# A change to a kernel

A Trainium2 kernel in Tile. Each change is traced through the code before it is run; then its result is given, and at the end why.

## The inputs

From the reference program:

~~~python
kernel_name = 'mk_seq_preln_d1_jaxref_r4_021d00'
~~~

The reference program's inputs, by name, type and shape:

~~~text
L0_attn_x: float32 [4, 2048, 256]
L0_attn_w_qkv: float32 [768, 256]
L0_attn_b_qkv: float32 [768]
L0_attn_w_o: float32 [256, 256]
L0_attn_b_o: float32 [256]
L0_ffn_w_gate: float32 [8, 256]
L0_ffn_w1: float32 [8, 256, 128]
L0_ffn_w2: float32 [8, 128, 256]
L0_ffn_w3: float32 [8, 256, 128]
L0_ffn_sw1: float32 [256, 256]
L0_ffn_sw2: float32 [256, 256]
L0_ffn_sw3: float32 [256, 256]
L0_ffn_expert_bias: float32 [8]
~~~

## The kernel

This version passes the check below.

~~~python
from contextlib import ExitStack
from collections import deque
import numpy as np
import concourse.bass as bass
import concourse.tile as tile
from concourse import mybir
F32 = mybir.dt.float32
F32R = mybir.dt.float32r
BF16 = mybir.dt.bfloat16
AF = mybir.ActivationFunctionType
ALU = mybir.AluOpType
AX = mybir.AxisListType
PSUM = bass.MemoryType.PSUM
DRAM = bass.MemoryType.DRAM
P = 128
D = 256
H = 16
C = 16
E = 8
HID = 128
QC = 512
TQ = QC // P
VW = 4 * (C + 1) + 15
EPS = 1e-5
SCALE = 1.0 / 16.0
BIG = 3e38
PACE = 0.55
CHAIN = 1
LWAIT = 1
PAT = ("S M1 X S M1 A M1 L X M1",)
def const_array(rows):
    cols, at, parts = {}, 0, []
    def put(name, a):
        nonlocal at
        a = np.broadcast_to(np.asarray(a, np.float32), (P, np.shape(a)[-1]))
        cols[name] = (at, at + a.shape[1])
        parts.append(a)
        at += a.shape[1]
    i = np.arange(P)
    put("ident", np.eye(P))
    put("ones", np.ones((P, P)))
    e = np.arange(E)
    put("tri8", (e[None, :] < e[:, None]).astype(np.float32).reshape(1, -1))
    g = np.arange(4)
    put("tri4", (g[None, :] < g[:, None]).astype(np.float32).reshape(1, -1))
    nt = rows // P
    put("rows", (2 * (np.arange(nt)[None, :, None] * P + i[:, None, None]) + np.arange(2)[None, None, :]).reshape(P, -1))
    return np.ascontiguousarray(np.concatenate(parts, 1)), cols
def pad_array(L):
    pad = np.zeros((32, L), np.float32)
    pad[15] = 1.0
    return pad
def body(tc, B, L, cols, x, wqkv, bqk, bst, bv, wo, bo, wg, w1, w2, w3, sw1, sw2, sw3, ebias, cst, pad, out):
    nc = tc.nc
    V, S, G, T = nc.vector, nc.scalar, nc.gpsimd, nc.tensor
    nchunk = B * L // QC
    NT = B * L // P
    NK = L // P
    NKC = L // QC
    NPER = L // QC
    MXS = 2 * 4 * 2 * NKC // NK
    ctx = ExitStack()
    pool = lambda name, bufs=1, space=None: ctx.enter_context(
        tc.tile_pool(name=name, bufs=bufs, **({"space": space} if space else {})))
    cp = pool("const")
    sb = pool("sb")
    ps_st = pool("ps_st", 2, PSUM)
    ps_av = pool("ps_av", 1, PSUM)
    ps_m = pool("ps_m", 3, PSUM)
    dr = pool("dr", 1, DRAM)
    r2 = lambda a: a.rearrange("p a b -> p (a b)")
    def mtile(name):
        return ps_m.tile([P, 512], F32, tag="m", name=name)
    NOSYNC = mybir.DependencyInfo(mybir.DependencyClass.NoSync, mybir.DependencyReason.DATA)
    chain = [None]
    def core(ins):
        if CHAIN and chain[0] is not None:
            tc.add_manual_dep(ins.ins, chain[0], NOSYNC, reason="order")
        chain[0] = ins.ins.name
    def rows(t, c):
        return t[c * QC:(c + 1) * QC, :].rearrange("(t p) d -> p t d", p=P)
    def xtile(name):
        return sb.tile([P, TQ, D], F32, tag="x", name=name, bufs=3)
    def f4(name, dt=F32):
        return sb.tile([P, 2, QC], dt, tag="f4", name=name, bufs=3)
    def hl(name):
        return [sb.tile([P, 2, QC], F32R, tag="hl", name=f"{name}{q}", bufs=4) for q in "hl"]
    xin = {}
    def load_x(ch):
        xin[ch] = xtile(f"x_{ch}")
        nc.sync.dma_start(xin[ch], rows(x, ch))
    load_x(0)
    cs = cp.tile([P, cst.shape[1]], F32, tag="cs", name="cs")
    nc.scalar.dma_start(cs, cst)
    K = {n: cs[:, a:b] for n, (a, b) in cols.items()}
    ident = K["ident"]
    def weight(name, src, early=False):
        n = src.shape[1]
        tmp = sb.tile([P, 2, n], F32, tag="et" if early else "sth", name=f"wt_{name}", bufs=6 if early else 2)
        (nc.scalar if early else nc.sync).dma_start(tmp, src.rearrange("(t p) n -> p t n", p=P))
        h, l = [cp.tile([P, 2, n], F32R, tag=f"{name}{q}", name=f"{name}{q}") for q in "hl"]
        S.copy(r2(h), r2(tmp))
        V.tensor_tensor(r2(l), r2(tmp), r2(h).bitcast(F32), ALU.subtract)
        return h, l
    b_qk = cp.tile([P, 4], F32, tag="b_qk", name="b_qk")
    nc.scalar.dma_start(b_qk, bqk)
    w_k = weight("w_k", wqkv[:, 256:512], True)
    w_q = weight("w_q", wqkv[:, 0:256], True)
    b_st = cp.tile([P, 6], F32, tag="b_st", name="b_st")
    nc.scalar.dma_start(b_st, bst)
    w_v = weight("w_v", wqkv[:, 512:768], True)
    def small(name, src, shape):
        t = cp.tile(shape, F32, tag=name, name=name)
        nc.scalar.dma_start(t, src)
        return t
    def mm3(o, lhs, rhs, lsl, rsl):
        k = 0
        for t in range(2):
            for a, b in ((0, 0), (0, 1), (1, 0)):
                T.matmul(o, lhs[a][:, t, lsl], rhs[b][:, t, rsl], start=k == 0, stop=k == 5)
                k += 1
    kst = [cp.tile([P, L], F32R, tag=f"kst{i}", name=f"kst{i}") for i in range(4)]
    qst = [cp.tile([P, QC], F32R, tag=f"qst{i}", name=f"qst{i}") for i in range(6)]
    kd = [dr.tile([H, 64, L], F32, tag=f"kd{i}", name=f"kd{i}") for i in range(2)]
    qd = [dr.tile([H, 64, L], F32, tag=f"qd{i}", name=f"qd{i}") for i in range(2)]
    vd = [dr.tile([P, 4, NK, VW], F32, tag=f"vd{i}", name=f"vd{i}") for i in range(2)]
    ad = [dr.tile([H, 32, L], F32, tag=f"ad{i}", name=f"ad{i}") for i in range(2)]
    resd = dr.tile([B * L, D], F32, tag="resd", name="resd")
    nhalf = cp.tile([P, TQ], F32, tag="nhalf", name="nhalf")
    V.memset(nhalf, -0.5)
    def fill_rows(t, r0, h0, h1, tok=slice(0, L)):
        src = pad[r0:r0 + 16, tok]
        nc.sync.dma_start(t[h0:h1, 48:64, tok], src.unsqueeze(0).broadcast_to([h1 - h0, 16, src.shape[1]]))
    def layernorm(X, Y, name):
        st = sb.tile([P, TQ, 6], F32, tag="bnst", name=f"st_{name}", bufs=2)
        mv = sb.tile([P, TQ, 2], F32, tag="bnmv", name=f"mv_{name}", bufs=2)
        rs = sb.tile([P, 2, TQ], F32, tag="bnrs", name=f"rs_{name}", bufs=2)
        for i in range(TQ):
            V.bn_stats(st[:, i, :], X[:, i, :])
            V.bn_aggr(mv[:, i, :], st[:, i, :])
            yield
        V.tensor_scalar(rs[:, 0, :], mv[:, :, 1], EPS, None, ALU.add)
        G.tensor_tensor(rs[:, 0, :], rs[:, 0, :], nhalf, ALU.pow)
        yield
        V.scalar_tensor_tensor(rs[:, 1, :], mv[:, :, 0], -1.0, rs[:, 0, :], ALU.mult, ALU.mult)
        yield
        for i in range(TQ):
            S.activation(Y[:, i, :], X[:, i, :], AF.Identity, scale=rs[:, 0, i:i + 1], bias=rs[:, 1, i:i + 1])
            if i % 2:
                yield
    def to_channels(src, name, keep=None, alloc=None, fast=False):
        f = keep if keep is not None or fast else f4(f"f_{name}")
        h, l = hl(f"t_{name}")
        for c in range(2):
            pt = (alloc or mtile)(f"pt_{name}{c}")
            for i in range(TQ):
                T.transpose(pt[:, i * P:(i + 1) * P], src[:, i, c * P:(c + 1) * P], ident)
            if fast:
                S.copy(h[:, c, :], pt)
                V.tensor_tensor(l[:, c, :], pt, h[:, c, :].bitcast(F32), ALU.subtract)
                if keep is not None:
                    S.copy(f[:, c, :], pt)
            else:
                S.copy(f[:, c, :], pt)
                S.copy(h[:, c, :], f[:, c, :])
                G.tensor_tensor(l[:, c, :], f[:, c, :], h[:, c, :].bitcast(F32), ALU.subtract)
            yield
        return h, l
    mark = {}
    def wait(n):
        for _ in range(n):
            yield
    xTs = {}
    def qk_proj(b, c, m, alloc=None, fast=False):
        n = f"{b}_{c}_{m}"
        xT = xTs[b, c]
        w = w_k if m >= 2 else w_q
        tok = slice(c * QC, (c + 1) * QC)
        pp = (alloc or mtile)(f"pp_{n}")
        mm3(pp, w, xT, slice((m % 2) * P, (m % 2 + 1) * P), slice(0, QC))
        hi = sb.tile([P, QC], F32R, tag="hi", name=f"hi_{n}", bufs=2)
        lo = sb.tile([P, QC], F32R, tag="lo", name=f"lo_{n}", bufs=2)
        if fast:
            S.activation(hi, pp, AF.Identity, bias=b_qk[:, m:m + 1])
            V.scalar_tensor_tensor(lo, pp, b_qk[:, m:m + 1], hi.bitcast(F32), ALU.add, ALU.subtract)
        else:
            f = sb.tile([P, QC], F32, tag="qkf", name=f"qkf_{n}", bufs=2)
            S.activation(f, pp, AF.Identity, bias=b_qk[:, m:m + 1])
            S.copy(hi, f)
            mark["G"] = G.tensor_tensor(lo, f, hi.bitcast(F32), ALU.subtract).ins
        h0 = 8 * (m % 2)
        dst = (kd if m >= 2 else qd)[b % 2]
        for r, src in enumerate((hi, hi, lo) if m >= 2 else (hi, lo, hi)):
            nc.sync.dma_start(dst[h0:h0 + 8, 16 * r:16 * r + 16, tok], src.bitcast(F32))
    def v_proj(b, c, half, alloc=None):
        n = f"{b}_{c}_{half}"
        xT = xTs[b, c]
        pv = (alloc or mtile)(f"pv_{n}")
        for j in range(2):
            i = 2 * half + j
            mm3(pv[:, j * D:(j + 1) * D], xT, w_v, slice(i * P, (i + 1) * P), slice(0, D))
        vt = sb.tile([P, 4, 2, VW], F32, tag="vt", name=f"vt_{n}", bufs=2)
        G.memset(vt, 1.0)
        for j in range(2):
            S.copy(vt[:, :, j, 0:68].rearrange("p g (h c) -> p g h c", c=17)[:, :, :, 0:16],
                   pv[:, j * D:(j + 1) * D].rearrange("p (g h c) -> p g h c", g=4, c=16))
        k0 = c * TQ + 2 * half
        nc.sync.dma_start(vd[b % 2][:, :, k0:k0 + 2, :], vt)
    xls = {}
    def norm(b, c):
        n = f"{b}_{c}"
        xls[b, c] = sb.tile([P, TQ, D], F32, tag="xn", name=f"xl_{n}", bufs=2)
        yield from layernorm(xin[b * NPER + c], xls[b, c], f"a{n}")
    def turn(b, c, alloc=None, fast=False):
        xTs[b, c] = yield from to_channels(xls[b, c], f"x{b}_{c}", alloc=alloc, fast=fast)
    def residual(b, c):
        ch = b * NPER + c
        X, xl = xin.pop(ch), xls.pop((b, c))
        for i in range(TQ):
            G.tensor_tensor(X[:, i, :], X[:, i, :], xl[:, i, :], ALU.add)
            G.tensor_tensor(X[:, i, :], X[:, i, :], b_o, ALU.add)
            yield
        nc.sync.dma_start(rows(resd, ch), X)
    def qkv(b, c):
        load_x(b * NPER + c)
        yield
        yield from norm(b, c)
        yield from turn(b, c)
        yield
        for m in (2, 3, 0, 1):
            qk_proj(b, c, m)
            yield
        for half in range(2):
            v_proj(b, c, half)
            yield
        yield from residual(b, c)
        del xTs[b, c]
    oh = cp.tile([P, NT, 2, E], BF16, tag="oh", name="oh")
    wgt = cp.tile([P, NT, 2], F32, tag="wgt", name="wgt")
    def route(ch, x2T):
        n = f"{ch}"
        r = lambda nm, shape, dt=F32: sb.tile(shape, dt, tag="r_" + nm, name=f"{nm}_{n}", bufs=1)
        lgT = mtile(f"lgT_{n}")
        for t in range(2):
            for i in range(TQ):
                T.matmul(lgT[32 * i:32 * i + 32, 0:P], w_g[:, t, :], x2T[:, t, i * P:(i + 1) * P],
                         start=t == 0, stop=t == 1, tile_position=(0, 32 * i))
        lgs = r("lgs", [P, P])
        S.copy(lgs, lgT[:, 0:P])
        yield
        lg = mtile(f"lg_{n}")
        T.transpose(lg[:, 0:P], lgs, ident)
        l3 = lg[:, 0:P].rearrange("p (t e) -> p t e", e=32)[:, :, 0:E]
        b3 = lambda a, w=E: a.unsqueeze(2).broadcast_to([P, TQ, w])
        mx = r("mx", [P, TQ])
        V.tensor_reduce(mx, l3, AX.X, ALU.max)
        sc = r("sc", [P, TQ, E])
        V.tensor_tensor(sc, l3, b3(mx), ALU.subtract)
        S.activation(sc, sc, AF.Exp)
        yield
        sm = r("sm", [P, TQ])
        V.tensor_reduce(sm, sc, AX.X, ALU.add)
        V.reciprocal(sm, sm)
        V.tensor_tensor(sc, sc, b3(sm), ALU.mult)
        sel = r("sel", [P, TQ, E])
        V.tensor_tensor(sel, sc, e_b.unsqueeze(1).broadcast_to([P, TQ, E]), ALU.add)
        gs = r("gs", [P, TQ, 4])
        s4 = sel.rearrange("p t (g k) -> p t g k", k=2)
        V.tensor_tensor(gs, s4[:, :, :, 0], s4[:, :, :, 1], ALU.add)
        yield
        def rank(val, w, tri, nm):
            gt = r("gt" + nm, [P, TQ, w, w])
            eq = r("eq" + nm, [P, TQ, w, w])
            rk = r("rk" + nm, [P, TQ, w])
            a = val.unsqueeze(2).broadcast_to([P, TQ, w, w])
            o = val.unsqueeze(3).broadcast_to([P, TQ, w, w])
            V.tensor_tensor(gt, a, o, ALU.is_gt)
            V.tensor_tensor(eq, a, o, ALU.is_equal)
            V.tensor_tensor(eq, eq, tri.rearrange("p (a b) -> p a b", a=w).unsqueeze(1).broadcast_to([P, TQ, w, w]), ALU.mult)
            yield
            V.tensor_tensor(gt, gt, eq, ALU.add)
            V.tensor_reduce(rk, gt, AX.X, ALU.add)
            return rk
        rg = yield from rank(gs, 4, K["tri4"], "4")
        kp = r("kp", [P, TQ, 4])
        V.tensor_scalar(kp, rg, 1.5, None, ALU.is_lt)
        k8 = r("k8", [P, TQ, 4, 2])
        V.tensor_tensor(k8, s4, kp.unsqueeze(3).broadcast_to([P, TQ, 4, 2]), ALU.mult)
        kn = r("kn", [P, TQ, 4])
        V.tensor_scalar(kn, kp, -1.0, BIG, ALU.add, ALU.mult)
        V.tensor_tensor(k8, k8, kn.unsqueeze(3).broadcast_to([P, TQ, 4, 2]), ALU.add)
        yield
        rk = yield from rank(k8.rearrange("p t g k -> p t (g k)"), E, K["tri8"], "8")
        yield
        tsl = slice(ch * TQ, (ch + 1) * TQ)
        tm = r("tm", [P, TQ, 2, E])
        for j in range(2):
            V.tensor_scalar(oh[:, tsl, j, :], rk, float(j), None, ALU.is_equal)
        V.tensor_tensor(tm, oh[:, tsl], sc.unsqueeze(2).broadcast_to([P, TQ, 2, E]), ALU.mult)
        V.tensor_reduce(wgt[:, tsl, :], tm, AX.X, ALU.add)
        yield
    ah = cp.tile([P, 2, HID], F32R, tag="ah", name="ah")
    al = cp.tile([P, 2, HID], F32R, tag="al", name="al")
    abT = cp.tile([P, E, 8], F32, tag="abT", name="abT")
    acc8 = cp.tile([8, D], F32, tag="acc8", name="acc8")
    x8 = cp.tile([P, 2, 8], F32, tag="x8", name="x8")
    def tables():
        with tc.issue_after(mark["G"]):
            G.memset(ah.bitcast(F32), 0.0)
            G.memset(al.bitcast(F32), 0.0)
        aT = sb.tile([P, 2, E, 8], F32, tag="aT8", name="aT8", bufs=1)
        bT = sb.tile([P, E, 8], F32, tag="bT8", name="bT8", bufs=1)
        wes = {}
        def load(e):
            wes[e] = sb.tile([P, 2, 2, HID], F32, tag="sth", name=f"we_{e}", bufs=2)
            for q in range(2):
                nc.sync.dma_start(wes[e][:, q], (w1, w3)[q][e].rearrange("(t p) n -> p t n", p=P))
        load(0)
        for e in range(E):
            if e + 1 < E:
                load(e + 1)
            yield from wait(3)
            pa = mtile(f"ta{e}")
            for q in range(2):
                for t in range(2):
                    T.matmul(pa[:, 8 * q:8 * q + 8], wes[e][:, q, t, :], x8[:, t, :], start=t == 0, stop=t == 1)
            S.copy(aT[:, 0, e, :], pa[:, 0:8])
            S.copy(bT[:, e, :], pa[:, 8:16])
        yield
        G.tensor_copy(aT[:, 1], aT[:, 0])
        G.tensor_tensor(abT, bT, aT[:, 0], ALU.mult)
        yield from wait(2)
        pt = mtile("tb")
        T.transpose(pt[:, 0:P], aT.rearrange("p d e j -> p (d e j)"), ident)
        for d in range(2):
            r0 = 64 * d
            S.copy(ah[r0:r0 + 64, d, :], pt[r0:r0 + 64, 0:P])
            V.tensor_tensor(al[r0:r0 + 64, d, :], pt[r0:r0 + 64, 0:P], ah[r0:r0 + 64, d, :].bitcast(F32), ALU.subtract)
        yield
    def moe():
        r = lambda nm, shape, dt=F32: sb.tile(shape, dt, tag="m_" + nm, name=f"m_{nm}", bufs=1)
        big = lambda nm, shape: sb.tile(shape, F32, tag="x", name=f"m_{nm}", bufs=3)
        cs_ = r("cs", [P, E])
        V.tensor_reduce(cs_, oh.rearrange("p t s e -> p e (t s)"), AX.X, ALU.add)
        pc = mtile("m_pc")
        T.matmul(pc[:, 0:E], K["ones"], cs_, start=True, stop=True)
        st = r("st", [P, 2, E + 1])
        G.memset(st, 0.0)
        V.tensor_copy(st[:, 0, 1:E + 1], pc[:, 0:E])
        cur = 0
        for d in (1, 2, 4):
            o, c = st[:, 1 - cur], st[:, cur]
            V.tensor_copy(o[:, 0:d + 1], c[:, 0:d + 1])
            V.tensor_tensor(o[:, d + 1:], c[:, d + 1:], c[:, 1:E + 1 - d], ALU.add)
            cur = 1 - cur
        cum = st[:, cur]
        NR = 2 * NT
        of = oh.rearrange("p t s e -> p (t s) e")
        wf = wgt.rearrange("p t s -> p (t s)")
        wsq = r("wsq", [P, NR])
        G.tensor_tensor(wsq, wf, wf, ALU.mult)
        oj = big("oj", [P, NR, E])
        G.tensor_tensor(oj, of, wsq.unsqueeze(2).broadcast_to([P, NR, E]), ALU.mult)
        ge = sb.tile([P, NR, E + 1], F32, tag="vst", name="m_ge", bufs=2)
        V.tensor_tensor(ge, K["rows"].unsqueeze(2).broadcast_to([P, NR, E + 1]),
                        cum.unsqueeze(1).broadcast_to([P, NR, E + 1]), ALU.is_ge)
        oe = big("oe", [P, NR, E])
        V.tensor_tensor(oe, ge[:, :, 0:E], ge[:, :, 1:E + 1], ALU.subtract)
        w_2 = [sb.tile([P, 4, D], F32, tag="x1", name=f"m_w2{h}", bufs=2) for h in range(2)]
        for h in range(2):
            nc.sync.dma_start(w_2[h], w2[4 * h:4 * h + 4].rearrange("e p n -> p e n"))
        yield
        pg = ps_av.tile([P, QC], F32, tag="av", name="pg")
        GR = 8
        NG = NR // GR
        ows, oTs, ths = {}, {}, {}
        def pick(g):
            sl = slice(g * GR, (g + 1) * GR)
            ob = sb.tile([P, GR, E, 8], BF16, tag="vt", name=f"ob_{g}", bufs=2)
            ow = ows[g] = sb.tile([P, GR, E, 8], F32, tag=("qkf", "lo")[g % 2], name=f"ow_{g}", bufs=2)
            ee = oe[:, sl, :].unsqueeze(3).broadcast_to([P, GR, E, 8])
            V.tensor_tensor(ob, ee, of[:, sl, :].unsqueeze(2).broadcast_to([P, GR, E, 8]), ALU.mult)
            G.tensor_tensor(ow, ee, oj[:, sl, :].unsqueeze(2).broadcast_to([P, GR, E, 8]), ALU.mult)
            pt = mtile(f"mo_{g}")
            obf = ob.rearrange("p r e j -> p (r e j)")
            for q in range(GR // 2):
                T.matmul(pt[:, q * P:(q + 1) * P], obf[:, q * P:(q + 1) * P], identb, start=True, stop=True)
            oT = oTs[g] = sb.tile([P, GR // 2, P], F32R, tag="hi", name=f"oT_{g}", bufs=2)
            V.tensor_copy(r2(oT), pt)
        def hidden(g):
            oT = oTs.pop(g)
            pu = ps_st.tile([P, 2, QC], F32, tag="st", name=f"mu_{g}")
            for q in range(4):
                for h, a in enumerate((ah, al)):
                    T.matmul(pu[:, q // 2, (q % 2) * 256:(q % 2 + 1) * 256], oT[:, q, :], r2(a), start=h == 0, stop=h == 1)
            th = ths[g] = sb.tile([P, GR, HID], F32, tag="et", name=f"mth_{g}", bufs=6)
            r0 = g * GR
            for q in range(4):
                S.activation(th[:, q, :], pu[:, 0, q * HID:(q + 1) * HID], AF.Sigmoid, scale=wf[:, r0 + q:r0 + q + 1])
            V.tensor_tensor(th[:, 4:8, :], pu[:, 1, :].rearrange("p (q h) -> p q h", q=4),
                            wf[:, r0 + 4:r0 + 8].unsqueeze(2).broadcast_to([P, 4, HID]), ALU.mult)
            S.activation(r2(th[:, 4:8, :]), r2(th[:, 4:8, :]), AF.Sigmoid)
        def gather(g):
            th, ow = ths.pop(g), ows.pop(g)
            for q in range(GR):
                ri = g * GR + q
                T.matmul(pg[:, 0:64], th[:, q, :], ow[:, q].rearrange("p e j -> p (e j)"),
                         start=ri == 0, stop=ri == NR - 1)
        for g in range(NG + 2):
            if g < NG:
                pick(g)
            if 1 <= g <= NG:
                hidden(g - 1)
            if g >= 2:
                gather(g - 2)
            yield
        gb = r("gb", [P, E, 8])
        V.tensor_tensor(gb, pg[:, 0:64].rearrange("p (e j) -> p e j", e=E), abT, ALU.mult)
        pr = mtile("m_pr")
        for e in range(E):
            T.matmul(pr[0:8, 0:D], gb[:, e, :], w_2[e // 4][:, e % 4, :], start=e == 0, stop=e == E - 1)
        V.tensor_tensor(acc8, pr[0:8, 0:D], acc8, ALU.add)
        nc.sync.dma_start(out[0:8, :], acc8)
        yield
    def heads_in(b, c, nh, aT, ahl, eng, lag):
        n = f"{b}_{c}"
        w = H * QC // P
        s1 = sb.tile([P, w], F32, tag="s1", name=f"s1_{n}", bufs=1)[0:nh * QC // w, :]
        tok = slice(c * QC, (c + 1) * QC)
        nc.sync.dma_start(s1, ad[b % 2][0:nh, 16, tok].rearrange("h (a n) -> h a n", n=w))
        parts = [(t, min(P, 16 * nh - P * t)) for t in range(2) if 16 * nh > P * t]
        for t, np_ in parts:
            nc.sync.dma_start(aT[0:np_, t, :], ad[b % 2][8 * t:8 * t + np_ // 16, 0:16, tok])
        yield from wait(1 + lag)
        V.reciprocal(s1, s1)
        rd = dr.tile([H * QC], F32, tag="rd", name=f"rd_{n}", bufs=2)
        nc.sync.dma_start(rd[0:nh * QC].rearrange("(p n) -> p n", n=w), s1)
        rb = f4(f"rb_{n}")
        for t, np_ in parts:
            nc.sync.dma_start(rb[0:np_, t, :], rd[8 * t * QC:(8 * t + np_ // 16) * QC].rearrange("(h q) -> h q", q=QC)
                              .unsqueeze(1).broadcast_to([np_ // 16, 16, QC]))
        yield from wait(3 + lag)
        for t, np_ in parts:
            eng.tensor_tensor(aT[0:np_, t, :], aT[0:np_, t, :], rb[0:np_, t, :], ALU.mult)
            S.copy(ahl[0][0:np_, t, :], aT[0:np_, t, :])
            eng.tensor_tensor(ahl[1][0:np_, t, :], aT[0:np_, t, :], ahl[0][0:np_, t, :].bitcast(F32), ALU.subtract)
    def post_a(b, c, ahl=None):
        ch = b * NPER + c
        n = f"{b}_{c}"
        fast = ahl is not None
        R = xtile(f"res_{n}")
        nc.sync.dma_start(R, rows(resd, ch))
        if not fast:
            ahl = hl(f"at_{n}")
            yield from heads_in(b, c, H, f4(f"aT_{n}"), ahl, G, 3 if b == B - 1 else 0)
            yield from wait(2)
        x1 = sb.tile([P, TQ, D], F32, tag="x1", name=f"x1_{n}", bufs=2)
        for half in range(2):
            po = mtile(f"po_{n}_{half}")
            for j in range(2):
                i = 2 * half + j
                mm3(po[:, j * D:(j + 1) * D], ahl, W["w_o"], slice(i * P, (i + 1) * P), slice(0, D))
            V.tensor_tensor(r2(x1[:, 2 * half:2 * half + 2, :]), po, r2(R[:, 2 * half:2 * half + 2, :]), ALU.add)
            yield
        x2 = sb.tile([P, TQ, D], F32, tag="xn", name=f"x2_{n}", bufs=2)
        yield from layernorm(x1, x2, f"b{n}")
        x2T = f4(f"x2T_{n}")
        x2hl = yield from to_channels(x2, f"x2{n}", keep=x2T, fast=fast)
        return ch, n, x1, x2T, x2hl
    last = {}
    def post_first(b, c):
        n = f"{b}_{c}l"
        last["ahl"] = hl(f"at_{n}")
        yield from heads_in(b, c, H - 4, f4(f"aT_{n}"), last["ahl"], G, 3)
    def last_heads(ao):
        pt = mtile("lh0")
        for i in range(TQ):
            T.transpose(pt[:, i * P:(i + 1) * P], ao[:, i * P:(i + 1) * P], ident)
        p4 = pt.rearrange("p (t h w) -> p t h w", t=TQ, w=32)
        rc = sb.tile([P, TQ, 4], F32, tag="rc", name="rc", bufs=1)
        at = sb.tile([P, TQ, P], F32, tag="qkf", name="lh_at", bufs=2)
        G.memset(at, 0.0)
        V.reciprocal(rc, p4[:, :, :, 16])
        V.tensor_tensor(at[:, :, 64:].rearrange("p t (h c) -> p t h c", c=16), p4[:, :, :, 0:16],
                        rc.unsqueeze(3).broadcast_to([P, TQ, 4, 16]), ALU.mult)
        pt = mtile("lh1")
        for i in range(TQ):
            T.transpose(pt[:, i * P:(i + 1) * P], at[:, i, :], ident)
        h, l = last["ahl"]
        S.copy(h[64:, 1, :], pt[64:, :])
        V.tensor_tensor(l[64:, 1, :], pt[64:, :], h[64:, 1, :].bitcast(F32), ALU.subtract)
    def post_b(ch, n, x1, x2T, x2hl, rt, eng=G):
        hT = f4(f"hT_{n}")
        hhl = hl(f"hT_{n}")
        for m in range(2):
            pa = mtile(f"pa_{n}_{m}")
            mm3(pa, W["s_1"], x2hl, slice(m * P, (m + 1) * P), slice(0, QC))
            th = sb.tile([P, QC], F32, tag="sth", name=f"th_{n}_{m}", bufs=2)
            S.activation(th, pa, AF.Tanh, scale=0.5)
            if eng is G:
                yield
            V.scalar_tensor_tensor(th, th, 1.0, pa, ALU.add, ALU.mult)
            yield
            next(rt, None)
            yield
            pb = mtile(f"pb_{n}_{m}")
            mm3(pb, W["s_3"], x2hl, slice(m * P, (m + 1) * P), slice(0, QC))
            V.scalar_tensor_tensor(hT[:, m, :], pb, 0.5, th, ALU.mult, ALU.mult)
            S.copy(hhl[0][:, m, :], hT[:, m, :])
            eng.tensor_tensor(hhl[1][:, m, :], hT[:, m, :], hhl[0][:, m, :].bitcast(F32), ALU.subtract)
            yield
            next(rt, None)
            yield
        yield
        for half in range(2):
            pd = mtile(f"pd_{n}_{half}")
            for j in range(2):
                i = 2 * half + j
                mm3(pd[:, j * D:(j + 1) * D], hhl, W["s_2"], slice(i * P, (i + 1) * P), slice(0, D))
            xv = r2(x1[:, 2 * half:2 * half + 2, :])
            V.tensor_tensor(xv, pd, xv, ALU.add)
            yield
        if ch == 0:
            S.copy(acc8, x1[0:8, 0, :])
            nc.sync.dma_start(out[8:P, :], x1[8:P, 0, :])
            nc.sync.dma_start(out[P:QC, :].rearrange("(t p) d -> p t d", p=P), x1[:, 1:, :])
        else:
            nc.sync.dma_start(rows(out, ch), x1)
    def both(a, b):
        live = [a, b]
        while live:
            for g in list(live):
                try:
                    next(g)
                except StopIteration:
                    live.remove(g)
            yield
    def post(b, c):
        end = b * NPER + c == nchunk - 1
        p = yield from post_a(b, c, last.get("ahl") if end else None)
        ch, x2T = p[0], p[3]
        rt = route(ch, x2T)
        next(rt)
        if ch == 0:
            G.tensor_copy(x8, x2T[:, :, 0:8])
            if B == 1:
                queue.append(tables())
        if not end:
            yield
            yield from post_b(*p, rt)
            yield from rt
        else:
            for _ in rt:
                pass
            yield from both(moe(), post_b(*p, iter(()), V))
    queue = deque()
    def pump(k=1):
        while k > 0 and queue:
            try:
                next(queue[0])
                k -= 1
            except StopIteration:
                queue.popleft()
    def drain(gen=None):
        while queue and (gen is None or gen in queue):
            pump()
    units = [(b, g, c) for b in range(B - 1) for g in range(4) for c in range(NPER)]
    units += [(B - 1, g, c) for h in range(2) for g in range(4) for c in range(h * NPER // 2, (h + 1) * NPER // 2)]
    fresh = [u == 0 or units[u][:2] != units[u - 1][:2] for u in range(len(units))]
    kset = np.cumsum(fresh) - 1
    vst = {}
    def kq(u, p):
        return kst[2 * int(kset[u] % 2) + p], qst[2 * (u % 3) + p]
    def load_k(u, cols):
        b, g, c = units[u]
        for p in range(2):
            h = 4 * g + 2 * p
            nc.sync.dma_start(kq(u, p)[0][:, cols].bitcast(F32), kd[b % 2][h:h + 2, :, cols].rearrange("h r n -> (h r) n"))
    def load_unit(u, keys=True):
        b, g, c = units[u]
        for p in range(2):
            h = 4 * g + 2 * p
            nc.sync.dma_start(kq(u, p)[1].bitcast(F32),
                              qd[b % 2][h:h + 2, :, c * QC:(c + 1) * QC].rearrange("h r n -> (h r) n"))
        if keys and fresh[u]:
            load_k(u, slice(0, L))
    def load_v(u):
        b, g, c = units[u]
        if fresh[u]:
            vst[kset[u]] = sb.tile([P, NK, VW], F32, tag="vst", name=f"vst_{kset[u]}", bufs=2)
            mark["D"] = nc.sync.dma_start(vst[kset[u]], vd[b % 2][:, g]).ins
    later = deque()
    qz = []
    def mx_stream():
        for u in range(len(units)):
            ms = sb.tile([P, 4, TQ, NKC], F32, tag="ms", name=f"ms_{u}", bufs=2)
            for kc in range(NKC):
                for p in range(2):
                    kt_, qt_ = kq(u, p)
                    for qt in range(TQ):
                        for j in range(2):
                            pm = mtile(f"mx_{u}_{kc}{p}{qt}{j}")
                            r0 = 64 * j
                            keys = slice(kc * QC, (kc + 1) * QC)
                            if u == 0:
                                T.matmul(pm, qz[p][:, j, qt * P:(qt + 1) * P], kt_[:, keys], start=True, stop=True)
                            else:
                                core(T.matmul(pm, qt_[r0:r0 + 63, qt * P:(qt + 1) * P], kt_[r0:r0 + 63, keys],
                                              start=True, stop=True))
                            mark["V"] = V.tensor_reduce(ms[:, 2 * p + j, qt, kc:kc + 1], pm, AX.X, ALU.max).ins
                            if (p, qt, kc, j) == (1, TQ - 1, NKC - 1, 1):
                                finish_mx(u, ms)
                            yield
    def finish_mx(u, ms):
        mm = sb.tile([P, 4 * TQ], F32, tag="mm", name=f"mm_{u}", bufs=2)
        V.tensor_reduce(mm, ms.rearrange("p h q k -> p (h q) k"), AX.X, ALU.max)
        def tr():
            pt = mtile(f"mt_{u}")
            ins = T.transpose(pt[0:4 * TQ, 0:P], mm, ident).ins
            mr = sb.tile([4 * TQ, P], F32R, tag="mr", name=f"mr_{u}", bufs=2)
            S.activation(mr, pt[0:4 * TQ, 0:P], AF.Copy, scale=-1.0)
            for p in range(2):
                qt_ = kq(u, p)[1]
                for j in range(2):
                    r0, h = 64 * j + 63, 2 * p + j
                    nc.sync.dma_start(qt_[r0:r0 + 1, :].bitcast(F32).rearrange("o (a n) -> o a n", n=P),
                                      mr[TQ * h:TQ * h + TQ, :].bitcast(F32))
            return ins
        later.append((LWAIT, tr))
    def finish_unit(u, av):
        b, g, c = units[u]
        if u == len(units) - 1:
            ao = sb.tile([P, QC], F32, tag="ao", name=f"ao_{u}", bufs=2)
            S.copy(ao, av)
            last_heads(ao)
            return
        ao = sb.tile([P, QC], F32, tag="ao", name=f"ao_{u}", bufs=2)
        S.copy(ao, av)
        nc.sync.dma_start(ad[b % 2][4 * g:4 * g + 4, :, c * QC:(c + 1) * QC].rearrange("h r n -> (h r) n"), ao)
    pair = []
    def alloc(name):
        if not pair:
            t = ps_st.tile([P, 2, QC], F32, tag="st", name=name)
            pair.extend((t[:, 1, :], t[:, 0, :]))
        return pair.pop()
    def run(gen):
        for _ in gen:
            pass
    def spread(w, name):
        t = sb.tile([P, 2, 2, 4, 64], F32R, tag="et", name=name, bufs=6)
        V.memset(t.rearrange("p q t h r -> p (q t h r)").bitcast(F32), 0.0)
        for q in range(2):
            for k in range(2):
                S.copy(t[:, q, k, :, 0:48].rearrange("p h (r i) -> p h r i", i=16),
                       w[q][:, k, 0:64].rearrange("p (h i) -> p h i", i=16).unsqueeze(2).broadcast_to([P, 4, 3, 16]))
        return [t[:, q].rearrange("p t h r -> p t (h r)") for q in range(2)]
    def stack(c, q, p, alloc, dst):
        n = f"{q}{c}{p}"
        ps = alloc(f"sk_{n}")
        mm3(ps, first[q], xTs[0, c], slice(p * P, (p + 1) * P), slice(0, QC))
        f = sb.tile([P, QC], F32, tag="qkf", name=f"sf_{n}", bufs=2)
        hi = sb.tile([P, QC], F32R, tag="hi", name=f"sh_{n}", bufs=2)
        S.activation(f, ps, AF.Identity, bias=b_st[:, 2 * q + p:2 * q + p + 1])
        S.copy(hi, f)
        V.scalar_tensor_tensor(dst, hi.bitcast(F32), b_st[:, 4 + q:5 + q], f, ALU.mult, ALU.add)
    def front(c, alloc=alloc):
        run(turn(0, c, alloc, fast=c < 2))
        for p in range(2):
            stack(c, 0, p, alloc, kst[p][:, c * QC:(c + 1) * QC])
    def proj(c, *ms):
        for m in ms:
            qk_proj(0, c, m, alloc)
    def v_pair(c):
        for half in range(2):
            v_proj(0, c, half, alloc)
    def maxima(n):
        for _ in range(n):
            next(mxs)
    load_x(1)
    load_x(2)
    for i in range(2):
        qz.append(sb.tile([P, 2, QC], F32R, tag="et", name=f"qz{i}", bufs=6))
        G.memset(r2(qz[i]).bitcast(F32), 0.0)
    mxs = mx_stream()
    first = [spread(w_k, "first_k"), spread(w_q, "first_q")]
    run(norm(0, 0))
    run(norm(0, 1))
    front(0, mtile)
    for p in range(2):
        stack(0, 1, p, alloc, qst[p])
        for j in range(2):
            r = slice(64 * j, 64 * j + 64)
            (G.tensor_copy if j else S.copy)(qz[p][r, j, :], qst[p][r, :].bitcast(F32))
    b_o = small("b_o", bo.partition_broadcast(P), [P, D])
    bvc = small("bvc", bv, [P, 2])
    wob = sb.tile([P, 2, QC], F32, tag="et", name="wob", bufs=6)
    nc.scalar.dma_start(wob[:, :, 0:D], wo.rearrange("(t p) n -> p t n", p=P))
    G.tensor_copy(wob[:, :, D:D + P], bvc.unsqueeze(2).broadcast_to([P, 2, P]))
    pb0 = mtile("bo")
    for t in range(2):
        T.matmul(pb0[:, :D], wob[:, t, D:D + P], wob[:, t, 0:D], start=t == 0, stop=t == 1)
    V.tensor_tensor(b_o, pb0[:, :D], b_o, ALU.add)
    norm2 = norm(0, 2)
    for _ in range(5):
        next(norm2)
    front(1)
    run(residual(0, 0))
    load_x(3)
    run(norm2)
    v_pair(0)
    maxima(16)
    proj(0, 0, 1, 2, 3)
    front(2)
    fill_rows(qd[0], 16, 0, 4)
    proj(1, 0)
    load_unit(1)
    v_pair(1)
    run(residual(0, 1))
    run(norm(0, 3))
    maxima(16)
    proj(1, 1, 2, 3)
    front(3)
    v_pair(2)
    run(residual(0, 2))
    maxima(16)
    v_pair(3)
    run(residual(0, 3))
    load_v(0)
    maxima(16)
    mt = later.popleft()[1]()
    with tc.issue_after(mt):
        proj(2, 0, 2)
    def rest():
        for c, m in ((3, 0), (3, 2), (2, 1), (3, 1), (2, 3), (3, 3)):
            qk_proj(0, c, m)
            yield
        for c in range(4):
            del xTs[0, c]
    def setup():
        yield
        for i in range(2):
            with tc.issue_after(mark["D"]):
                fill_rows(kd[i], 0, 0, H)
                fill_rows(qd[i], 16, 0 if i else 4, H)
            yield
        with tc.issue_after(mark["G"]):
            G.memset(w_g, 0.0)
            G.tensor_copy(identb, ident)
        nc.sync.dma_start(w_g[:, :, 0:E], wg.rearrange("(t p) n -> p t n", p=P))
        nc.sync.dma_start(e_b, ebias.partition_broadcast(P))
        for n, src in (("w_o", wo), ("s_1", sw1), ("s_3", sw3), ("s_2", sw2)):
            with tc.issue_after(mark["S"]), tc.issue_after(mark["V"]):
                W[n] = weight(n, src)
            yield
    W = {}
    w_g = cp.tile([P, 2, 32], F32, tag="w_g", name="w_g")
    e_b = cp.tile([P, E], F32, tag="e_b", name="e_b")
    identb = cp.tile([P, P], BF16, tag="identb", name="identb")
    LEAD = max(1, NK // 4)
    for _ in range(LEAD * MXS):
        next(mxs, None)
    chain[0] = None
    ready = []
    av = None
    def do_av():
        nonlocal av
        while ready:
            u, kt, es = ready.pop(0)
            if kt == 0:
                av = ps_av.tile([P, QC], F32, tag="av", name=f"av_{u}")
            b, g, c = units[u]
            for q in range(4):
                core(T.matmul(av[32 * q:32 * q + 32, :], vst[kset[u]][:, kt, 17 * q:17 * q + 32], es[q // 2][:, q % 2, :],
                              start=kt == 0, stop=kt == NK - 1, tile_position=(0, 32 * q)))
            if kt == NK - 1:
                finish_unit(u, av)
                if b == B - 1 and g == 3 and u < len(units) - 1:
                    queue.append(post(b, c))
                if u == len(units) - 2:
                    queue.append(post_first(B - 1, NPER - 1))
    nqkv = {}
    credit = [0.0]
    queue.append(rest())
    queue.append(setup())
    for u, (b, g, c) in enumerate(units):
        if u % 4 == 0:
            w = u % (4 * NPER) // 4
            if b + 1 < B and w < NPER:
                nqkv[b + 1] = qkv(b + 1, w)
                queue.append(nqkv[b + 1])
            if b and w < NPER:
                queue.append(post(b - 1, w))
            if B > 1 and b == B - 1 and w == 0:
                queue.append(tables())
        for kt in range(NK):
            es = []
            for op in PAT[kt % len(PAT)].split():
                if op == "S":
                    p = len(es)
                    kt_, qt_ = kq(u, p)
                    st = ps_st.tile([P, 2, QC], F32, tag="st", name=f"st_{u}_{kt}_{p}")
                    for j in range(2):
                        r0 = 64 * j
                        core(T.matmul(st[:, j, :], kt_[r0:r0 + 64, kt * P:(kt + 1) * P], qt_[r0:r0 + 64, :], start=True, stop=True))
                    et = sb.tile([P, 2, QC], F32, tag="et", name=f"et_{u}_{kt}_{p}", bufs=6)
                    mark["S"] = S.activation(et, st, AF.Exp, scale=SCALE).ins
                    es.append(et)
                elif op[0] == "M":
                    for _ in range(int(op[1:]) * MXS // 4):
                        next(mxs, None)
                elif op == "A":
                    do_av()
                elif op == "L":
                    for _ in range(len(later)):
                        left, run = later.popleft()
                        if left <= 0:
                            run()
                        else:
                            later.append((left - 1, run))
                elif op == "X":
                    credit[0] += 2.0 if u >= len(units) - 2 else PACE
                    while credit[0] >= 1:
                        credit[0] -= 1
                        pump(1)
            ready.append((u, kt, es))
            if kt == NK - LEAD - 1 and u + 2 < len(units):
                if units[u + 2][0] != units[u][0] and units[u + 2][0] in nqkv:
                    drain(nqkv[units[u + 2][0]])
                load_unit(u + 2)
            if kt == NK // 2 and u + 1 < len(units):
                load_v(u + 1)
    drain()
    do_av()
    while later:
        later.popleft()[1]()
    queue.append(post(B - 1, NPER - 1))
    drain()
    ctx.close()
def stack_bias(b):
    t = np.zeros((2, 2, 2, 4, 16), np.float32)
    for q, b0 in enumerate((256, 0)):
        t[q, :, :, 0:3] = b[b0:b0 + 64].reshape(2, 2, 1, 16)
    t[0, :, :, 3, 15] = 1.0
    r = np.arange(P) % 64 // 16
    return np.concatenate([t.reshape(4, P).T] + [-(r == k)[:, None].astype(np.float32) for k in (2, 1)], 1)
def _layout(inputs, B, L):
    f = lambda n: np.ascontiguousarray(inputs[n])
    cst, cols = const_array(B * L)
    a = {
        "x": f("L0_attn_x").reshape(B * L, D),
        "wqkv": f("L0_attn_w_qkv").T,
        "bqk": f("L0_attn_b_qkv")[:512].reshape(4, P).T,
        "bv": f("L0_attn_b_qkv")[512:].reshape(2, P).T,
        "wo": f("L0_attn_w_o").T,
        "bo": f("L0_attn_b_o"),
        "wg": f("L0_ffn_w_gate").T,
        "w1": f("L0_ffn_w1"),
        "w2": f("L0_ffn_w2"),
        "w3": f("L0_ffn_w3"),
        "sw1": f("L0_ffn_sw1").T,
        "sw2": f("L0_ffn_sw2").T,
        "sw3": f("L0_ffn_sw3").T,
        "ebias": f("L0_ffn_expert_bias"),
        "cst": cst,
        "pad": pad_array(L),
        "bst": stack_bias(f("L0_attn_b_qkv")),
    }
    return {k: np.ascontiguousarray(v) for k, v in a.items()}, cols
def kernel(**inputs):
    import concourse.bacc as bacc
    from concourse.bass_utils import run_bass_kernel_spmd
    inputs = {k: np.asarray(v) for k, v in inputs.items()}
    B, L, _ = inputs["L0_attn_x"].shape
    a, cols = _layout(inputs, B, L)
    nc = bacc.Bacc("TRN2", target_bir_lowering=False, num_devices=1)
    args = {n: nc.dram_tensor(n, v.shape, mybir.dt.from_np(v.dtype), kind="ExternalInput").ap() for n, v in a.items()}
    out = nc.dram_tensor("out", (B * L, D), F32, kind="ExternalOutput").ap()
    with tile.TileContext(nc) as tc:
        body(tc, B, L, cols, out=out, **args)
    r = run_bass_kernel_spmd(nc, [a], core_ids=[0])
    return r.results[0]["out"].reshape(B, L, D)
~~~

## The check

Each version is built for the chip and then run in the instruction-level simulator with its race detector on. The run must end, and the outputs must be finite and agree with the reference within bounds. A version can fail by a data race, a semaphore race, a deadlock, NaN or inf, wrong values, a read of memory that it has not written, or a refusal by the build. The simulator fills memory that was never written with NaN and refuses most reads of bytes that still belong to an earlier tile. Tile gives a tile its slot at its first write; tiles of one tag take their slots in the order in which the code first writes them, while other ready work may be reordered; a deadlock over slots is found when the kernel is built.

## Change 1, to the kernel above

~~~diff
--- before.py
+++ after.py
@@ -50,7 +50,7 @@
     pad = np.zeros((32, L), np.float32)
     pad[15] = 1.0
     return pad
-def body(tc, B, L, cols, x, wqkv, bqk, bst, bv, wo, bo, wg, w1, w2, w3, sw1, sw2, sw3, ebias, cst, pad, out):
+def body(tc, B, L, cols, x, wqkv, bqk, wst, bst, bv, wo, bo, wg, w1, w2, w3, sw1, sw2, sw3, ebias, cst, pad, out):
     nc = tc.nc
     V, S, G, T = nc.vector, nc.scalar, nc.gpsimd, nc.tensor
     nchunk = B * L // QC
@@ -74,7 +74,7 @@
     NOSYNC = mybir.DependencyInfo(mybir.DependencyClass.NoSync, mybir.DependencyReason.DATA)
     chain = [None]
     def core(ins):
-        if CHAIN and chain[0] is not None:
+        if chain[0] is not None:
             tc.add_manual_dep(ins.ins, chain[0], NOSYNC, reason="order")
         chain[0] = ins.ins.name
     def rows(t, c):
@@ -86,33 +86,40 @@
     def hl(name):
         return [sb.tile([P, 2, QC], F32R, tag="hl", name=f"{name}{q}", bufs=4) for q in "hl"]
     xin = {}
-    def load_x(ch):
-        xin[ch] = xtile(f"x_{ch}")
+    def load_x(ch, **kw):
+        xin[ch] = sb.tile([P, TQ, D], F32, name=f"x_{ch}", **(kw or dict(tag="x", bufs=3)))
         nc.sync.dma_start(xin[ch], rows(x, ch))
     load_x(0)
     cs = cp.tile([P, cst.shape[1]], F32, tag="cs", name="cs")
-    nc.scalar.dma_start(cs, cst)
     K = {n: cs[:, a:b] for n, (a, b) in cols.items()}
     ident = K["ident"]
-    def weight(name, src, early=False):
-        n = src.shape[1]
-        tmp = sb.tile([P, 2, n], F32, tag="et" if early else "sth", name=f"wt_{name}", bufs=6 if early else 2)
-        (nc.scalar if early else nc.sync).dma_start(tmp, src.rearrange("(t p) n -> p t n", p=P))
-        h, l = [cp.tile([P, 2, n], F32R, tag=f"{name}{q}", name=f"{name}{q}") for q in "hl"]
-        S.copy(r2(h), r2(tmp))
-        V.tensor_tensor(r2(l), r2(tmp), r2(h).bitcast(F32), ALU.subtract)
+    def load_w(src, tag, bufs):
+        tmp = sb.tile([P, 2, src.shape[1]], F32, tag=tag, name="wt", bufs=bufs)
+        nc.sync.dma_start(tmp, src.rearrange("(t p) n -> p t n", p=P))
+        return tmp
+    def split(name, tmp, out=None):
+        h, l = out or [cp.tile([P, 2, tmp.shape[2]], F32R, tag=f"{name}{q}", name=f"{name}{q}") for q in "hl"]
+        S.copy(h, tmp)
+        V.tensor_tensor(l, tmp, h.bitcast(F32), ALU.subtract)
         return h, l
-    b_qk = cp.tile([P, 4], F32, tag="b_qk", name="b_qk")
-    nc.scalar.dma_start(b_qk, bqk)
-    w_k = weight("w_k", wqkv[:, 256:512], True)
-    w_q = weight("w_q", wqkv[:, 0:256], True)
-    b_st = cp.tile([P, 6], F32, tag="b_st", name="b_st")
-    nc.scalar.dma_start(b_st, bst)
-    w_v = weight("w_v", wqkv[:, 512:768], True)
     def small(name, src, shape):
         t = cp.tile(shape, F32, tag=name, name=name)
-        nc.scalar.dma_start(t, src)
+        nc.sync.dma_start(t, src)
         return t
+    t_k = load_w(wst[0], "x1", 2)
+    nc.sync.dma_start(cs, cst)
+    b_st = small("b_st", bst, [P, 6])
+    t_q = load_w(wst[1], "x1", 2)
+    load_x(1)
+    t_v = load_w(wqkv[:, 512:768], "vst", 2)
+    load_x(2)
+    b_qk = small("b_qk", bqk, [P, 4])
+    b_o = small("b_o", bo.partition_broadcast(P), [P, D])
+    bvc = small("bvc", bv, [P, 2])
+    wob = sb.tile([P, 2, QC], F32, tag="et", name="wob", bufs=6)
+    nc.sync.dma_start(wob[:, :, 0:D], wo.rearrange("(t p) n -> p t n", p=P))
+    t_qk = load_w(wqkv[:, 0:512], "vst", 2)
+    load_x(3, tag="et", bufs=6)
     def mm3(o, lhs, rhs, lsl, rsl):
         k = 0
         for t in range(2):
@@ -218,8 +225,12 @@
         X, xl = xin.pop(ch), xls.pop((b, c))
         for i in range(TQ):
             G.tensor_tensor(X[:, i, :], X[:, i, :], xl[:, i, :], ALU.add)
+            if i % 2:
+                yield
+        for i in range(TQ):
             G.tensor_tensor(X[:, i, :], X[:, i, :], b_o, ALU.add)
-            yield
+            if i % 2:
+                yield
         nc.sync.dma_start(rows(resd, ch), X)
     def qkv(b, c):
         load_x(b * NPER + c)
@@ -646,15 +657,7 @@
     def run(gen):
         for _ in gen:
             pass
-    def spread(w, name):
-        t = sb.tile([P, 2, 2, 4, 64], F32R, tag="et", name=name, bufs=6)
-        V.memset(t.rearrange("p q t h r -> p (q t h r)").bitcast(F32), 0.0)
-        for q in range(2):
-            for k in range(2):
-                S.copy(t[:, q, k, :, 0:48].rearrange("p h (r i) -> p h r i", i=16),
-                       w[q][:, k, 0:64].rearrange("p (h i) -> p h i", i=16).unsqueeze(2).broadcast_to([P, 4, 3, 16]))
-        return [t[:, q].rearrange("p t h r -> p t (h r)") for q in range(2)]
-    def stack(c, q, p, alloc, dst):
+    def stack(c, q, p, dst):
         n = f"{q}{c}{p}"
         ps = alloc(f"sk_{n}")
         mm3(ps, first[q], xTs[0, c], slice(p * P, (p + 1) * P), slice(0, QC))
@@ -663,75 +666,75 @@
         S.activation(f, ps, AF.Identity, bias=b_st[:, 2 * q + p:2 * q + p + 1])
         S.copy(hi, f)
         V.scalar_tensor_tensor(dst, hi.bitcast(F32), b_st[:, 4 + q:5 + q], f, ALU.mult, ALU.add)
-    def front(c, alloc=alloc):
-        run(turn(0, c, alloc, fast=c < 2))
+    def keys(c):
         for p in range(2):
-            stack(c, 0, p, alloc, kst[p][:, c * QC:(c + 1) * QC])
-    def proj(c, *ms):
-        for m in ms:
+            stack(c, 0, p, kst[p][:, c * QC:(c + 1) * QC])
+            yield
+    def parts_of(name, tmp):
+        t = sb.tile([P, 2, 2, D], F32R, tag="et", name=name, bufs=6)
+        return split(name, tmp, (t[:, 0], t[:, 1]))
+    def proj(*cms):
+        for c, m in cms:
             qk_proj(0, c, m, alloc)
-    def v_pair(c):
+            yield
+    def values(c):
         for half in range(2):
             v_proj(0, c, half, alloc)
-    def maxima(n):
+            yield
+    def bias_o():
+        G.tensor_copy(wob[:, :, D:D + P], bvc.unsqueeze(2).broadcast_to([P, 2, P]))
+        pb0 = alloc("bo")
+        for t in range(2):
+            T.matmul(pb0[:, :D], wob[:, t, D:D + P], wob[:, t, 0:D], start=t == 0, stop=t == 1)
+        V.tensor_tensor(b_o, pb0[:, :D], b_o, ALU.add)
+        yield
+    def weave(*gens, every=1):
+        gen = (x for g in gens for x in g)
+        for k in range(16):
+            next(mxs)
+            if k % every == 0:
+                next(gen, None)
+        run(gen)
+    def steps(gen, n):
         for _ in range(n):
-            next(mxs)
-    load_x(1)
-    load_x(2)
-    for i in range(2):
-        qz.append(sb.tile([P, 2, QC], F32R, tag="et", name=f"qz{i}", bufs=6))
-        G.memset(r2(qz[i]).bitcast(F32), 0.0)
+            next(gen)
     mxs = mx_stream()
-    first = [spread(w_k, "first_k"), spread(w_q, "first_q")]
-    run(norm(0, 0))
-    run(norm(0, 1))
-    front(0, mtile)
-    for p in range(2):
-        stack(0, 1, p, alloc, qst[p])
-        for j in range(2):
-            r = slice(64 * j, 64 * j + 64)
-            (G.tensor_copy if j else S.copy)(qz[p][r, j, :], qst[p][r, :].bitcast(F32))
-    b_o = small("b_o", bo.partition_broadcast(P), [P, D])
-    bvc = small("bvc", bv, [P, 2])
-    wob = sb.tile([P, 2, QC], F32, tag="et", name="wob", bufs=6)
-    nc.scalar.dma_start(wob[:, :, 0:D], wo.rearrange("(t p) n -> p t n", p=P))
-    G.tensor_copy(wob[:, :, D:D + P], bvc.unsqueeze(2).broadcast_to([P, 2, P]))
-    pb0 = mtile("bo")
-    for t in range(2):
-        T.matmul(pb0[:, :D], wob[:, t, D:D + P], wob[:, t, 0:D], start=t == 0, stop=t == 1)
-    V.tensor_tensor(b_o, pb0[:, :D], b_o, ALU.add)
-    norm2 = norm(0, 2)
-    for _ in range(5):
-        next(norm2)
-    front(1)
-    run(residual(0, 0))
-    load_x(3)
-    run(norm2)
-    v_pair(0)
-    maxima(16)
-    proj(0, 0, 1, 2, 3)
-    front(2)
-    fill_rows(qd[0], 16, 0, 4)
-    proj(1, 0)
-    load_unit(1)
-    v_pair(1)
-    run(residual(0, 1))
-    run(norm(0, 3))
-    maxima(16)
-    proj(1, 1, 2, 3)
-    front(3)
-    v_pair(2)
-    run(residual(0, 2))
-    maxima(16)
-    v_pair(3)
-    run(residual(0, 3))
-    load_v(0)
-    maxima(16)
-    mt = later.popleft()[1]()
-    with tc.issue_after(mt):
-        proj(2, 0, 2)
+    first = [None, None]
+    W = {}
+    ENG = mybir.EngineType
+    with tc.manual_schedule(engines={ENG.PE, ENG.DVE, ENG.Activation}):
+        for i in range(2):
+            qz.append(sb.tile([P, 2, QC], F32R, tag="et", name=f"qz{i}", bufs=6))
+            G.memset(r2(qz[i]).bitcast(F32), 0.0)
+        n0, n1 = norm(0, 0), norm(0, 1)
+        steps(n0, 6)
+        first[0] = parts_of("f_k", t_k)
+        run(n0)
+        steps(n1, 4)
+        run(turn(0, 0, mtile, fast=True))
+        steps(n1, 1)
+        run(keys(0))
+        first[1] = parts_of("f_q", t_q)
+        run(n1)
+        for p in range(2):
+            stack(0, 1, p, qst[p])
+            for j in range(2):
+                r = slice(64 * j, 64 * j + 64)
+                (G.tensor_copy if j else S.copy)(qz[p][r, j, :], qst[p][r, :].bitcast(F32))
+        w_v = split("w_v", t_v)
+        weave(turn(0, 1, alloc, fast=True), keys(1), values(0), bias_o(), residual(0, 0), norm(0, 2))
+        w_q = split("w_q", t_qk[:, :, 0:D])
+        w_k = split("w_k", t_qk[:, :, D:2 * D])
+        weave(turn(0, 2, alloc), keys(2), values(1), proj((1, 0)), residual(0, 1), norm(0, 3))
+        fill_rows(qd[0], 16, 0, 4)
+        load_unit(1)
+        weave(turn(0, 3, alloc), keys(3), values(2), proj((0, 0), (0, 2)), residual(0, 2))
+        weave(values(3), proj((1, 2), (2, 0), (2, 2)), residual(0, 3))
+        load_v(0)
+        mt = later.popleft()[1]()
+        run(proj((3, 0), (3, 2)))
     def rest():
-        for c, m in ((3, 0), (3, 2), (2, 1), (3, 1), (2, 3), (3, 3)):
+        for c, m in [(c, m) for m in (1, 3) for c in range(4)]:
             qk_proj(0, c, m)
             yield
         for c in range(4):
@@ -750,9 +753,8 @@
         nc.sync.dma_start(e_b, ebias.partition_broadcast(P))
         for n, src in (("w_o", wo), ("s_1", sw1), ("s_3", sw3), ("s_2", sw2)):
             with tc.issue_after(mark["S"]), tc.issue_after(mark["V"]):
-                W[n] = weight(n, src)
-            yield
-    W = {}
+                W[n] = split(n, load_w(src, "sth", 2))
+            yield
     w_g = cp.tile([P, 2, 32], F32, tag="w_g", name="w_g")
     e_b = cp.tile([P, E], F32, tag="e_b", name="e_b")
     identb = cp.tile([P, P], BF16, tag="identb", name="identb")
@@ -843,12 +845,18 @@
     t[0, :, :, 3, 15] = 1.0
     r = np.arange(P) % 64 // 16
     return np.concatenate([t.reshape(4, P).T] + [-(r == k)[:, None].astype(np.float32) for k in (2, 1)], 1)
+def stack_weights(w):
+    t = np.zeros((2, 4, 4, 16, D), np.float32)
+    for q, b0 in enumerate((256, 0)):
+        t[q, :, 0:3] = w[b0:b0 + 64].reshape(4, 1, 16, D)
+    return t.reshape(2, D, D).transpose(0, 2, 1)
 def _layout(inputs, B, L):
     f = lambda n: np.ascontiguousarray(inputs[n])
     cst, cols = const_array(B * L)
     a = {
         "x": f("L0_attn_x").reshape(B * L, D),
         "wqkv": f("L0_attn_w_qkv").T,
+        "wst": stack_weights(f("L0_attn_w_qkv")),
         "bqk": f("L0_attn_b_qkv")[:512].reshape(4, P).T,
         "bv": f("L0_attn_b_qkv")[512:].reshape(2, P).T,
         "wo": f("L0_attn_w_o").T,
~~~

### Trace

1. The hunks, in diff order.
 - `body` gains the DRAM input `wst`, and `_layout` supplies it from `stack_weights`.
 - `core` drops `CHAIN and`.
 - `load_x` takes `**kw`, so x_3 can use tag "et".
 - `weight` becomes `load_w` plus `split`. Staging tiles use "x1" (t_k, t_q), "vst" (t_v, t_qk) and "sth" (setup). All head DMAs go to the sync queue.
 - b_o, bvc and wob are loaded early.
 - `residual` is split into two loops.
 - `spread` is gone; `stack` loses its `alloc` argument; `front`, `proj`, `v_pair` and `maxima` become generators `keys`, `proj`, `values` and the driver `weave`, and the inline code that sums `b_o` becomes the generator `bias_o`.
 - The head is rewritten under `tc.manual_schedule` for PE, DVE and Activation.
 - `rest` changes its list of (c, m).
 - `W = {}` moves up.

2. `CHAIN` is 1, so the `core` condition is unchanged.

3. Is `wst` right? `stack_weights` puts rows b0..b0+63 of w into slots [4 heads, 3 copies, 16, D], leaves the fourth 16 rows zero, and transposes to (2, 256 in, 256 out). The old `spread` built 4 heads × 64 columns, each head's 16 columns repeated three times in columns 0:48 and 48:64 zero. The layout matches: index 0 is b0=256 (keys) and index 1 is queries, as `first[0]` and `first[1]` expect. Closed.

4. Does `split` have legal operands? `t_qk[:, :, 0:D]` has shape [128, 2, 256]; `wqkv[:, 0:512]` holds q in 0:256 and k in 256:512, so w_q and w_k get their own columns. The ScalarE copy and the VectorE subtract work SBUF to SBUF with all operands starting at partition 0. Closed.

5. Tags "x1" and "vst". t_k and t_q are 2 KiB in a 4 KiB tag. With four chunks in the head, NPER = 4, L = 2048 and NK = 16, so a vst tile is 16·83·4 = 5312 B; t_qk takes 4096 B. `load_v(0)` is the third "vst" tile and waits for t_v, whose readers are in `split("w_v", t_v)`, earlier in the code. Closed.

6. Tag "et" has 6 slots. First writes are wob, x_3, qz0, qz1, f_k, f_q: exactly six. The seventh is `et_0_0_0` in the main loop. wob ends with `bias_o` in the first weave, x_3 with `residual(0, 3)` in the last. Both are earlier in code. Closed.

7. Tag "x" holds x_0, x_1, x_2 in 3 slots. Tag "xn" has 2: xl_0_0 and xl_0_1. xl_0_2 is made by `norm(0, 2)` after `residual(0, 0)` in the first weave's chain, and xl_0_3 follows `residual(0, 1)`. Each needed release is earlier in code. The `layernorm` yields number 4+1+1+2 = 8, so `steps(n0, 6)` and `steps(n1, 4)`, then 1, do not exhaust either generator. Closed.

8. Unit 0 maxima: one kc takes 2·4·2 = 16 steps, and each `weave` runs 16 after the keys of that kc were produced: kc=0 in weave 1, kc=1 in weave 2, and so on. The fourth weave reaches kc=3 and `finish_mx`, which fills `later` before `later.popleft()`. Closed.

9. Tag "hl". The unchanged line is `tag="hl", name=f"{name}{q}", bufs=4`. Each `turn(0, c, ...)` takes two tiles (h and l), kept as `xTs[0, c]`. Four slots hold two chunks. The question is which chunk has finished when each next one is first written.
 - turn(0,0): slots 1 and 2. turn(0,1): slots 3 and 4.
 - turn(0,2), in the second weave, is the fifth and sixth tile. Its first write `S.copy(f...)`, `S.copy(h[:, c, :], f[:, c, :])` needs the release of the tiles of xTs[0,0], or else of xTs[0,1].
 - Readers of xTs[0,0] in code: `keys(0)`, `stack(0, 1, p, ...)` and `values(0)` are before; `proj((0, 0), (0, 2))` is in the third weave; and `rest` has `[(c, m) for m in (1, 3) for c in range(4)]`, so (0,1) and (0,3) come in the main loop.
 - Readers of xTs[0,1]: `keys(1)`, `values(1)`, `proj((1, 0))`, `proj(... (1, 2) ...)` and again `rest` with (1,1) and (1,3).
 The old head did `proj(0, 0, 1, 2, 3)` before `front(2)`, and `proj(1, 0)` then `proj(1, 1, 2, 3)` before `front(3)`; its `rest` only touched chunks 2 and 3. So two live chunks sufficed there. The new order keeps all four chunks live until `rest`: eight tiles against four slots.

10. Could reordering rescue it? The scheduler would have to run qk_proj(0,0,1) and (0,0,3) before turn(0,2) writes h. In `rest`, `qk_proj(0, c, m)` passes no alloc, so `pp` is an `mtile`, tag "m". Tiles of a tag are first written in code order. That pp comes after every `mx_0_...` tile of unit 0, including kc=2. The kc=2 matmul reads `kt_[:, keys]` with columns 1024:1536 of kst, written by `stack(2, 0, p, ...)` in `keys(2)`, which reads xTs[0,2].

11. The cycle is therefore: xTs[0,2] h waits for a slot; slots 1 and 2 wait for the qk_proj(0,0,1) matmul; that waits its turn in tag "m" behind the kc=2 maxima; those wait for kst chunk 2; that waits for xTs[0,2]. Slots 3 and 4 give the same cycle through qk_proj(0,1,1). If `manual_schedule` also holds PE, DVE and Activation to code order, as its name suggests, that only tightens the cycle; its definition is not printed and the argument does not need it.

12. Remaining places, briefly. `fill_rows(qd[0], 16, 0, 4)` and `load_unit(1)` follow proj((1,0)); unit 1 is (0,0,1) when B > 1, or c=1 of g=0 otherwise, reading chunk 1 of queries m=0, which proj((1,0)) wrote. `load_v(0)` follows all `values`. `b_o` is written by DMA and summed in `bias_o` before the residual loop reads it. These close.

13. Weighing: the only fault found is step 9, and it holds on every schedule, because the tag order fixes both ends of the cycle. Slot deadlocks are reported when the kernel is built, before any simulated value, so it is met first. The forecast is a deadlock over the "hl" slots at the first write of the third chunk's transposed tiles.

Verdict before the run: it deadlocks (chance of passing: 4 in 100).

### Result

The version deadlocked.

~~~text
DeadlockException: Deadlock detected!
Tile wt_1465 (needed by I-1466, InstDMACopy from kernel.py::98) is waiting for a slot of tag 'sth' of pool 'sb' (bufs=2); all of that tag's slots are held by wt_1396, wt_1428.
Tile vt_0_2_0_650 (needed by I-651, InstMemset from kernel.py::210) is waiting for a slot of tag 'vt' of pool 'sb' (bufs=2); all of that tag's slots are held by vt_0_1_0_479, vt_0_1_1_500.
Tile t_x0_2h_415 (needed by I-422, InstTensorCopy from kernel.py::172) is waiting for a slot of tag 'hl' of pool 'sb' (bufs=4); all of that tag's slots are held by t_x0_0h_168, t_x0_0l_169, t_x0_1h_252, t_x0_1l_253.
Tile x_7_6814 (needed by I-6815, InstDMACopy from kernel.py::91) is waiting for a slot of tag 'x' of pool 'sb' (bufs=3); all of that tag's slots are held by x_4_1537, x_5_3044, x_6_4911.
If the tiles on a line above must be live at the same time, raise bufs= for their tag or give some of them another tag.
  line 886, in kernel: with tile.TileContext(nc) as tc:
~~~

## Trying a fix

Step 9 found it: `t_x0_2h_415` waits for 'hl' (bufs=4), held by the pairs of `t_x0_0` and `t_x0_1`, whose (0, 1), (0, 3), (1, 1) and (1, 3) readers stand in `rest`. Those projections, with the others of their chunk, can be put before the turn that needs their slots; eight slots add 16 KiB to an almost full SBUF.

~~~diff
--- before.py
+++ after.py
@@ -726,14 +726,14 @@
         w_q = split("w_q", t_qk[:, :, 0:D])
         w_k = split("w_k", t_qk[:, :, D:2 * D])
-        weave(turn(0, 2, alloc), keys(2), values(1), proj((1, 0)), residual(0, 1), norm(0, 3))
+        weave(proj((0, 0), (0, 1), (0, 2), (0, 3)), turn(0, 2, alloc), keys(2), values(1), proj((1, 0)), residual(0, 1), norm(0, 3))
         fill_rows(qd[0], 16, 0, 4)
         load_unit(1)
-        weave(turn(0, 3, alloc), keys(3), values(2), proj((0, 0), (0, 2)), residual(0, 2))
-        weave(values(3), proj((1, 2), (2, 0), (2, 2)), residual(0, 3))
+        weave(proj((1, 1), (1, 2), (1, 3)), turn(0, 3, alloc), keys(3), values(2), residual(0, 2))
+        weave(values(3), proj((2, 0), (2, 2)), residual(0, 3))
         load_v(0)
         mt = later.popleft()[1]()
         run(proj((3, 0), (3, 2)))
     def rest():
-        for c, m in [(c, m) for m in (1, 3) for c in range(4)]:
+        for c, m in [(c, m) for m in (1, 3) for c in (2, 3)]:
             qk_proj(0, c, m)
             yield
~~~

Every reader of chunk 0 now precedes `turn(0, 2, alloc)`, and every reader of chunk 1 precedes `turn(0, 3, alloc)`, so four slots suffice even in strict code order. Each of the 16 projections still runs once, and chunks 2 and 3 are freed by `rest` before the next batch. No space is added. The 'sth', 'vt' and 'x' lines look like followers of the same block. The remaining risk is a race or value fault in the new head that the deadlock hid. Chance of passing: 87 in 100.

The patched version passed the check.

The run confirms that four 'hl' slots suffice once each early chunk's projections precede the turn that needs its slots, and that the deadlock hid no second fault that this check finds; the patched version was not run on a chip. The patch cures the fault. It takes back part of the change's new order: seven projections move earlier, ahead of the turns in the second and third `weave`. The hunks were not tested apart.

## Why change 1 failed

The rule that decides the case is in the stated check: a tile gets its slot at its first write, and tiles of one tag are first written in code order. A reader that itself writes a new tile therefore cannot run before an earlier tile of that same tag that is blocked: `qk_proj(0, 0, 1)` in `rest` writes an "m" tile that stands behind the kc=2 maxima, and these need the keys of the blocked chunk 2. Before the change, `proj(0, 0, 1, 2, 3)` preceded `front(2)`, `proj(1, 1, 2, 3)` preceded `front(3)`, and `rest` touched only chunks 2 and 3.

On a chip. The build stops while the instructions are being ordered, so no program exists and nothing reaches a chip.

The trace in hindsight. The forecast was right. Step 9 decided it: eight tiles live against `bufs=4`, with the holders that it predicted. Steps 10 and 11 close the escape through reordering, by way of tag "m". Step 11's remark on `manual_schedule` is a guess, as its definition is not printed, and the cycle does not rest on it. The trace named no second fault, and the patched version passed without any edit aimed at the waits on 'vt', 'sth' and 'x', so those waits needed no repair of their own.

To carry over. When a change moves a tile's last reader to a later phase, count the tiles of its tag that are then live together against `bufs`, and check whether that reader itself waits, directly or through other work, on a tile still queued for a slot.
